# A change to a kernel

A Trainium2 kernel in raw Bass. Each change is traced through the code before it is run; then its result is given, and at the end why.

## The inputs

From the reference program:

~~~python
kernel_name = 'mk_seq_postln_d1_jaxref_r8_39df27'
_drawn_inputs = setup_inputs
def setup_inputs(seed: int=0):
    np.random.seed(seed)
    _w = jnp.asarray
    def _L0_attn_setup():
        import jax, jax.numpy as jnp
        import numpy as np
        D_MODEL = 128
        NUM_HEADS = 16
        D_K = D_MODEL // NUM_HEADS
        ROPE_THETA = 10000.0
        def _apply_rope(t):
            S, dk = (t.shape[-2], t.shape[-1])
            inv_freq = 1.0 / ROPE_THETA ** (jnp.arange(0, dk, 2) / dk)
            angles = jnp.outer(jnp.arange(S), inv_freq)
            cos = jnp.repeat(jnp.cos(angles), 2, axis=-1).astype(t.dtype)
            sin = jnp.repeat(jnp.sin(angles), 2, axis=-1).astype(t.dtype)
            t_even = t[..., 0::2]
            t_odd = t[..., 1::2]
            t_rot = jnp.stack([-t_odd, t_even], axis=-1).reshape(t.shape)
            return t * cos + t_rot * sin
        key = jax.random.key(seed)
        kx, kq, kk, kv, ko = jax.random.split(key, 5)
        B, S = (4, 256)
        std = (2.0 / (D_MODEL + D_MODEL)) ** 0.5
        def w(k):
            return jax.random.truncated_normal(k, -3.0, 3.0, (D_MODEL, D_MODEL), jnp.float32) * std
        return {'x': jax.random.normal(kx, (B, S, D_MODEL), jnp.float32), 'Wq': w(kq), 'Wk': w(kk), 'Wv': w(kv), 'Wo': w(ko)}
    _L0_attn_in = _L0_attn_setup()
    def _L0_ffn_setup():
        import jax, jax.numpy as jnp
        import numpy as np
        B, S, H, E, F = (2, 256, 128, 8, 512)
        key = jax.random.key(seed)
        k1, k2, k3, k4 = jax.random.split(key, 4)
        h = jax.random.normal(k1, (B, S, H), dtype=jnp.float32)
        Wr = jax.random.normal(k2, (H, E), dtype=jnp.float32) / np.sqrt(H)
        W1 = jax.random.normal(k3, (E, H, F), dtype=jnp.float32) / np.sqrt(H)
        W2 = jax.random.normal(k4, (E, F, H), dtype=jnp.float32) / np.sqrt(F)
        return {'h': h, 'Wr': Wr, 'W1': W1, 'W2': W2}
    _L0_ffn_in = _L0_ffn_setup()
    _d = {'L0_attn_x': _L0_attn_in['x'], 'L0_attn_Wq': _L0_attn_in['Wq'], 'L0_attn_Wk': _L0_attn_in['Wk'], 'L0_attn_Wv': _L0_attn_in['Wv'], 'L0_attn_Wo': _L0_attn_in['Wo'], 'L0_ffn_Wr': _L0_ffn_in['Wr'], 'L0_ffn_W1': _L0_ffn_in['W1'], 'L0_ffn_W2': _L0_ffn_in['W2']}
    _x0 = _d['L0_attn_x']
    _d['L0_attn_x'] = jax.random.normal(jax.random.fold_in(jax.random.key(seed), 1), (4, 1024, 128), dtype=_x0.dtype)
    del _x0
    return _d
def setup_inputs(seed=0):
    import zlib
    import numpy as np
    out = dict(_drawn_inputs(seed))
    spreads = {}
    factors = {}
    for name, (base, spread) in spreads.items():
        noise = np.random.default_rng([zlib.crc32(name.encode()), seed]).standard_normal(out[name].shape)
        drawn = base * np.exp(spread * noise) if base else spread * noise
        out[name] = jnp.asarray(drawn.astype(out[name].dtype))
    for name, factor in factors.items():
        out[name] = (out[name] * factor).astype(out[name].dtype)
    return out
~~~

## The kernel

This version passes the check below. Parts that the changes do not touch are left out, as marked.

~~~python
from contextlib import ExitStack
import numpy as np
import concourse.bass as bass
from concourse import mybir
F32 = mybir.dt.float32
BF16 = mybir.dt.bfloat16
U32 = mybir.dt.uint32
F32R = mybir.dt.float32r
ALU = mybir.AluOpType
ACT = mybir.ActivationFunctionType
AX = mybir.AxisListType
P = 128
D = 128
H = 16
DK = D // H
G = 4
NG = H // G
NEG = -3.0e38
EPS = 1e-5
# ... lines 20 to 26 left out
def score_items():
    out = []
    for half in range(2):
        for j in range(4 * half + 4):
            w = 512 - max(0, P * j - 512 * half)
# ... lines 32 to 42 stand in the diff
NE, NM = len(E_ITEMS), len(M_ITEMS)
M_HALF = sum(1 for m in M_ITEMS if m[0] == 0)
E_HALF = sum(1 for e in E_ITEMS if e[0] == 0)
DIAGONAL = [j >= 4 * half for half, j, _ in E_ITEMS]
PV_GROUPS = sorted({(half, j) for half, j, _ in E_ITEMS})
PV_LAST = [max(n for n, e in enumerate(E_ITEMS) if e[:2] == g) for g in PV_GROUPS]
GROUP_OF = [PV_GROUPS.index(e[:2]) for e in E_ITEMS]
PV_PARTS = [1 if j == 0 else GROUP_OF.count(n) for n, (_, j) in enumerate(PV_GROUPS)]
NPV = len(PV_GROUPS)
IN_SLOT = ("E", "M", "MT", "N", "P", "AT", "O", "XT", "LG", "CT", "D")
LEAD = 7
# ... lines 54 to 59 stand in the diff
def maxima_of(db, g):
    items = [("M", db, g, m) for m in range(NM)]
    return items[:M_HALF + 2] + [("MT", db, g, 0)] + items[M_HALF + 2:]
def frame(db, g, maxima, extra, start=0, stop=NE, late=0):
    e_work = [0 if e < start + late else (512 - max(0, P * j - 512 * half)) * len(heads)
# ... lines 65 to 67 left out
    steps, n = [], 0
# ... lines 69 to 76 left out
def output_steps(db, g, first):
    before = {} if first else {2: [("C", *unit_before(db, g), 1)], 4: [("N", *unit_before(db, g), 1)]}
# ... lines 79 to 81 left out
        before[1] = [("MT", db, g, 1)]
# ... lines 83 to 88 left out
        for e, steps in plan.items():
# ... lines 90 to 97 left out
def ending(db):
    one = lambda kind, m=0: (kind, db, 0, m)
    choice = [one("R", i) for i in range(CHOICE_STEPS)]
    rank = [one("K", i) for i in range(RANK_STEPS)]
# ... lines 102 to 107 left out
def laid(*units):
    return [("V", 1, g, 0) for g in units]
def numbered(steps, pad=True):
    out, n = [], 0
    if pad:
        steps = steps + [("D", 0, 0, i) for i in range(-sum(x[0] in IN_SLOT for x in steps) % SLOTS)]
    for step in steps:
        out.append((*step, n))
        n += step[0] in IN_SLOT
    return out, n
def units_2_3(last):
    if last:
        weights = {5: [("W2", 0, 0, 0)]}
        table = [("B", 0, 0, m) for m in range(TABLE_STEPS)]
        first_tiles = {2: table[:8], 3: table[8:16], 5: table[16:24], 6: table[24:],
                       9: [("BT", 0, 0, 0)] + [("LD", 0, 0, k) for k in range(LOADS_AHEAD)]}
        return (frame(0, 2, maxima_of(0, 3), merge(output_steps(0, 2, False), weights))
# ... lines 125 to 131 stand in the diff
    return (frame(1, 0, maxima_of(1, 1), merge(output_steps(1, 0, False), end0, own))
            + frame(1, 1, maxima_of(1, 2), merge(output_steps(1, 1, False), end1)))
def steps_before():
    steps = [("P", 1, 0, m) for m in (0, 3, 4)] + [("G", 1, 1, i) for i in range(SPLIT_STEPS)] + [("SQ", 1, 0, 1)]
# ... lines 136 to 142 left out
    steps += frame(1, 0, second[LEAD:], extra, start=E_HALF)
# ... lines 144 to 150 stand in the diff
             7: [one("L", 2), one("LS")], 9: [one("L", 3)], 10: [one("L", 4), one("LP")], 12: [one("L", 5)], 13: [one("L", 6)],
             14: [one("XT")], 16: [one("LG", 0)], 17: [one("LG", 1)], 23: [one("CT")]}
    choice = {18 + i: [one("R", m) for m in range(max(0, 5 * i - 2), min(5 * i + 3, CHOICE_STEPS))] for i in range(5)}
    rank = {24 + i: [one("K", 4 * i + j) for j in range(4)] for i in range(4)}
# ... lines 155 to 163 stand in the diff
    steps, n = numbered(units_2_3(True) + [("C", 0, NG - 1, 1)], pad=False)
# ... lines 165 to 171 stand in the diff
        out.append((*step, n))
        n += SLOTS if step[0] in IN_SLOT else 0
    return steps + out, len(steps)
def build(nc, x, Wq, Wk, Wv, Wo, Wr, W1, W2, cos, sin, out):
    B, S, _ = x.shape
    E, _, F = W1.shape
    NT = S // P
    FC = F // P
    T = B * NT
    BLANKS = E - 1
    NUMBERS = GROUP_TILES[0] + 1
    GROUP_T = (T - NT, NT)
    REGION = [(t + 1) * P for t in GROUP_T]
# ... lines 185 to 188 left out
    DW = D + 2
    SCALE = float(DK) ** -0.5
    assert S == 1024 and D == P and F == 512 and E == 8
    before, n_before = steps_before()
    body, n_body = steps_of_batch()
    tail, n_attention = steps_of_tail()
# ... lines 195 to 197 left out
    with ctx:
        def sb(name, shape, dt=F32):
            return ctx.enter_context(nc.sbuf_tensor(name, shape, dt))
        def sem(name):
            return ctx.enter_context(nc.semaphore(name))
        slot = [ctx.enter_context(nc.psum_tensor(f"slot{i}", [P, 2, 512], F32)) for i in range(SLOTS)]
        opsum = [ctx.enter_context(nc.psum_tensor(f"opsum{i}", [P, 512], F32)) for i in range(2)]
        ident = sb("ident", [P, P])
# ... lines 206 to 209 left out
        neg_half = sb("neg_half", [P, NT])
        blank = sb("blank", [P, E + BLANKS + 1, DW])
        counts = sb("counts", [P, NUMBERS], mybir.dt.int32)
        first_rows = sb("first_rows", [P, 2, E])
# ... lines 214 to 216 left out
        xall = sb("xall", [P, T, D])
# ... lines 218 to 222 left out
        x_rows = [nc.dram_tensor(f"x_rows{i}", (E * REGION[i] + BLANKS * P, DW), F32).ap() for i in range(2)]
        y_rows = nc.dram_tensor("y_rows", ((2 * T + E + BLANKS) * P, D), F32).ap()
# ... lines 225 to 236 left out
        rope = wide_rope[:, 0:S]
# ... lines 238 to 244 stand in the diff
        stq = [sb(f"stq{g}", [P, 2, 2, 512]) for g in range(NG)]
        stk = [early[:, 2 * S * g:2 * S * (g + 1)].rearrange("p (h k) -> p h k", h=2) for g in range(2)]
        stk += [sb(f"stk{g}", [P, 2, S])[:, :, :] for g in range(2, NG)]
# ... lines 248 to 255 left out
        res = rest[:, :].rearrange("p (t d) -> p t d", t=NT)
        sq = rope.rearrange("p (t d) -> p t d", t=NT)
# ... lines 258 to 260 left out
        rs = sb("rs", [P, 4, NT])
        row_f = sb("row_f", [P, 2, NT])
        tbl = cosT[:, 0:8 * GROUP_TILES[0]].rearrange("p (i t) -> p i t", i=8)
        x1 = (sb("x1", [P, NT, DW]), wide_rope[:, :].rearrange("p (t d) -> p t d", t=NT))
        y_of = sb("y_of", [P, 2, NT])
        xr = sb("xr", [P, 2, NT], U32)
        XB, SB, YB = 16, 4, 8
        def over(name, shape, at):
            return nc.alloc_sbuf_tensor_at(name, shape, F32, offset=at)
        yk = [over(f"yk{b}", [P, 2, NT, D], stq_at + 8 * S * b) for b in range(B)]
        xins = over("xins", [P, XB, DW], vaug_at)
        xin = [xins[:, i, :] for i in range(XB)]
# ... lines 273 to 276 left out
        stats = vraw[:, 0, 0:B * 4 * NT].rearrange("p (b i t) -> p b i t", b=B, i=4)
        x_ps = [opsum[0][:, 0:P], slot[1][:, 0, 0:P]]
        y_ps = [opsum[1][:, 0:D], slot[1][:, 1, 0:D]]
        hid_ps = [slot[0][:, i, :] for i in range(2)]
        q_dram = nc.dram_tensor("q_dram", (B, H, 2, DK, S), F32).ap()
        k_dram = nc.dram_tensor("k_dram", (B, H, 4, DK, S), F32).ap()
        x_in = sem("x_in")
        x_rest_in = sem("x_rest_in")
        ident_done = sem("ident_done")
        zeroed = [sem(f"zeroed{g}") for g in range(NG)]
# ... lines 287 to 291 left out
        vaug_done = sem("vaug_done")
        split_chain = sem("split_chain")
        parts_out = sem("parts_out")
        stack_in = [sem(f"stack_in{g}") for g in range(NG)]
# ... lines 296 to 299 left out
        osb_done = sem("osb_done")
# ... lines 301 to 310 stand in the diff
        x1_twin = sem("x1_twin")
        x1_kept = sem("x1_kept")
# ... lines 313 to 325 left out
        tile_in = [sem(f"tile_in{i}") for i in range(XB)]
# ... lines 327 to 330 left out
        hid_out = sem("hid_out")
        y_made = sem("y_made")
# ... lines 333 to 339 stand in the diff
        out_ready = sem("out_ready")
        out_stored = sem("out_stored")
        PART_STORES, STACK_LOADS = 16 * 6, 16 * 10
        N_CONSTS = 19 + 2 * NG
        UNITS = NG * B
        phase = ctx.enter_context(ExitStack())
# ... lines 346 to 356 stand in the diff
            n = next(x[4] for x in steps if x[:4] == (kind, db, g, m))
            s, used = slot_of(b, n)
            eng.wait_ge(left[s], used + 1)
        def place(heads, h, w):
            return h % 2, (h // 2) * w if len(heads) == G else 0
# ... lines 362 to 379 stand in the diff
            elif m == 1:
                eng.wait_ge(norm_chain, 4 * b + 1)
# ... lines 382 to 421 stand in the diff
            if m == 0:
                taken(eng, b, steps_with(b), "LG", 0, 0, 1)
            elif m == 2:
                eng.wait_ge(rt_exp, b + 1)
            else:
                eng.wait_ge(rt_chain, RT * b + m)
# ... lines 428 to 448 left out
            elif m == 17:
                ins = v.tensor_scalar(y_of[:, :, :], y_of[:, :, :], 1.0, float(NT * P), ALU.mult, ALU.add)
            elif m == 18:
                ins = v.tensor_tensor(rs[:, 2, :], rs[:, 0, :], rs[:, 1, :], ALU.add)
# ... lines 453 to 466 stand in the diff
                ins = v.tensor_tensor(g, before_it[:, 0], run[:, 0:NT, :], ALU.add)
# ... lines 468 to 485 stand in the diff
            elif m == 1:
                ops.tensor_scalar(parts[:, which, 0, :].bitcast(U32), rope.bitcast(U32), HIGH_BITS, None,
# ... lines 488 to 492 left out
        def _(sp):
            xv = x.rearrange("b (t p) d -> p (b t) d", p=P)
            sp.dma_start(xall[:, 0:NT, :], xv[:, 0:NT, :]).then_inc(x_in, 16)
            for dst, src in ((wq, Wq), (wk, Wk), (wv, Wv), (wo, Wo), (cosT, cos), (sinT, sin)):
                sp.dma_start(dst[:, :], src).then_inc(w_in, 16)
            sp.dma_start(xall[:, NT:, :], xv[:, NT:, :]).then_inc(x_rest_in, 16)
            sp.dma_start(wr[:, :], Wr).then_inc(wr_in, 16)
            sp.dma_start(w1s[:, :, :], W1.rearrange("e h f -> h e f")).then_inc(we_in, 16)
            def store_parts(bb, which):
                sp.wait_ge(split_chain, SPLIT_STEPS * (2 * bb + 2 - which))
                for at, part in enumerate(((0, 1), (0, 0, 1, 1))[which]):
                    sp.dma_start((q_dram, k_dram)[which][bb, :, at], parts[:, which, part, :]).then_inc(parts_out, 16)
            def load_stack(bb, g):
                sp.wait_ge(parts_out, PART_STORES * (bb + 1))
                for a in range(2):
                    heads = q_dram[bb, G * g:G * g + G].rearrange("(j a) n d s -> a (n d) j s", a=2)[a]
# ... lines 509 to 523 left out
            for i in range(2):
                for t in range(BLANKS):
                    if i == 0 and t == 0:
                        sp.wait_ge(consts, N_CONSTS)
                    at = E * REGION[i] + P * t
                    sp.dma_start(x_rows[i][at:at + P, :], blank[:, E + t, :]).then_inc(spare_in, 16)
            def row_tails(i):
                sp.wait_ge(table_done, TABLE_STEPS * (i + 1))
                for e in range(E):
                    row = sp.value_load(tinfo[i][0:1, 2, e:e + 1], min_val=REGION[i] * e, max_val=REGION[i] * (e + 1) - P)
                    sp.dma_start(x_rows[i][bass.ds(row, P), :], blank[:, e, :]).then_inc(tails_in, 16)
            def load_tile(k):
                i = group_of(k)
                if within(k) == 0:
                    sp.wait_ge(scattered, 16 * 2 * sum(GROUP_T[:i + 1]))
                    sp.wait_ge(tails_in, 16 * E * (i + 1))
                    sp.wait_ge(spare_in, 16 * 2 * BLANKS)
                if k == 0:
                    sp.wait_ge(pv_done, 1 + NPV * (UNITS - 1))
                if k >= XB:
                    sp.wait_ge(y_stored[(k - XB) % YB], 16 * ((k - XB) // YB + 1))
# ... lines 545 to 558 stand in the diff
                        store_parts(b + db, m)
                    if kind == "SK":
                        if steps is before:
                            sp.wait_ge(zeroed[g], 3)
                        else:
                            sp.wait_ge(pv_done, 1 + NPV * (NG * b + g + 1))
# ... lines 565 to 567 left out
                    if kind == "W2":
                        sp.wait_ge(pv_done, 1 + NPV * (NG * b + 2))
                        sp.dma_start(w2s[:, :, :, :], W2.rearrange("e (c p) h -> p e c h", p=P)).then_inc(w2_in, 16)
                    if kind == "BT":
                        row_tails(g)
# ... lines 573 to 584 stand in the diff
            pe.wait_ge(ident_done, 2)
            pe.wait_ge(x_in, 16)
            def pv_group(b, steps, db, g, n, part):
                half, j = PV_GROUPS[n]
# ... lines 589 to 593 left out
                if j == 0 and part == 0:
                    if half == 0:
                        pe.wait_ge(vaug_done, u + 1)
                    pe.wait_ge(osb_done, 2 * u + 1 + half)
                for h in range(G):
                    k = next(k for k in range(NE) if GROUP_OF[k] == n and h in E_ITEMS[k][2])
                    bank, col = place(E_ITEMS[k][2], h, w)
                    mm = nc.tensor.matmul(opsum[half][32 * h:32 * h + 32, 512 - w + first:512 - w + last],
                                          vaug[g][:, j, h, :], probs[k % RING][:, bank, col + first:col + last],
                                          start=(j == 0), stop=(j == 4 * half + 3), skip_group_check=True)
                if part + 1 == PV_PARTS[n]:
                    mm.then_inc(pv_done, 1)
            def fill(b, steps, kind, db, g, m, n):
                s, used = slot_of(b, n)
                ps = slot[s]
                if not (steps is before and n < SLOTS):
                    pe.wait_ge(left[s], used)
# ... lines 611 to 620 stand in the diff
                        pe.wait_ge(w_in, 96)
                        pe.wait_ge(wrot, 4)
                    if m < 5:
                        w = (wq, wqr, wk, wkr)[m - 1]
                        for c in range(2):
                            mm = nc.tensor.matmul(ps[:, c, :], w[:, :], xT[:, 512 * c:512 * c + 512],
                                                  start=True, stop=True)
                    else:
                        for t in range(NT):
                            mm = nc.tensor.matmul(at(t), xT[:, P * t:P * t + P], wv[:, :], start=True, stop=True,
                                                  skip_group_check=True)
                elif kind == "M":
                    half, i, part, keys, heads = M_ITEMS[m]
# ... lines 634 to 638 left out
                    for h in heads:
# ... lines 640 to 642 left out
                        mm = nc.tensor.matmul(ps[:, bank, col:col + keys], stq[g][rows, half, j, P * (i % 4):P * (i % 4) + P].bitcast(F32R),
# ... lines 644 to 750 left out
            def section(b, steps):
                waiting = []
                for kind, db, g, m, n in steps:
# ... lines 754 to 765 left out
                    if kind == "E":
                        while waiting:
                            wdb, wg, group, part = waiting[0]
                            item = PV_LAST[group]
                            late = part == 1
# ... lines 771 to 774 left out
                    if kind == "E":
                        if m in PV_LAST:
                            group = PV_LAST.index(m)
                            waiting += [(db, g, group, part) for part in range(PV_PARTS[group])]
# ... lines 779 to 782 left out
        def _(act):
            act.sem_inc(osb_done, 2)
            def first_weights(k):
# ... lines 786 to 788 left out
                    act.wait_ge(table_done, TABLE_STEPS * (group_of(k) + 1))
# ... lines 790 to 796 stand in the diff
                for kind, db, g, m, n in steps:
# ... lines 798 to 802 left out
                    if kind == "P" and m == 5:
                        act.wait_ge(filled[s], used + 1)
                        if steps is not before:
                            act.wait_ge(vaug_done, NG * (b + 1))
                        nc.scalar.activation(vraw[:, :, :].rearrange("p a c -> p (a c)"), flat,
                                             ACT.Copy).then_inc(left[s], 1)
                    if kind == "E":
                        half, j, heads = E_ITEMS[m]
                        if not (steps is before and g == 0 and m < RING):
                            e = m - RING
                            act.wait_ge(pv_done, 2 + NPV * (NG * (b + db) + g + e // NE) + GROUP_OF[e % NE])
# ... lines 814 to 817 left out
                    if kind == "C":
                        act.wait_ge(pv_done, 1 + NPV * (NG * (b + db) + g) + (NPV if m else 4))
# ... lines 820 to 823 left out
                    if kind == "XT":
                        act.wait_ge(x1_done, b + 1)
                        nc.scalar.activation(x1[1][:, :, 0:D], x1[0][:, :, 0:D], ACT.Copy).then_inc(x1_twin, 1)
# ... lines 827 to 829 left out
                    if kind == "T":
                        if m < ALL_TILES:
                            first_weights(m)
# ... lines 833 to 841 stand in the diff
            def stack_keys(g):
                for a in range(2):
                    ones = slice(TILE_ROWS * a + PRODUCT_ROWS, TILE_ROWS * (a + 1))
# ... lines 845 to 847 left out
            for w, r in ((wq, wqr), (wk, wkr)):
                pair = w[:, :].rearrange("p (c two) -> p c two", two=2)
                rot = r[:, :].rearrange("p (c two) -> p c two", two=2)
                nc.vector.tensor_scalar(rot[:, :, 0], pair[:, :, 1], -1.0, None, ALU.mult).then_inc(wrot, 1)
                nc.vector.tensor_copy(rot[:, :, 1], pair[:, :, 0]).then_inc(wrot, 1)
            def section(b, steps):
                for kind, db, g, m, n in steps:
# ... lines 855 to 873 left out
                    if kind == "M":
# ... lines 875 to 878 left out
                        if len(heads) == G:
                            src = ps[:, :, 0:2 * keys].rearrange("p a (j k) -> p a j k", j=2)
                            dst = out_[:, :, :, q]
                        else:
                            src = ps[:, :, 0:keys]
                            dst = out_[:, :, heads[0] // 2, q]
                        nc.vector.tensor_reduce(dst, src, AX.X, ALU.max, negate=True).then_inc(left[s], 1)
# ... lines 886 to 893 left out
                    if kind == "N":
# ... lines 895 to 899 left out
                        nc.vector.tensor_tensor(
                            attn[:, 4 * m:4 * m + 4, G * DK * g:G * DK * (g + 1)].rearrange("p t (h c) -> p t h c", h=G),
                            view[:, :, :, 0:DK], rsum[:, m, :, :].unsqueeze(3).to_broadcast([P, 4, G, DK]),
# ... lines 903 to 913 stand in the diff
                        nc.vector.tensor_copy(rt[0][:, :, :].rearrange("p t e -> p (t e)")[:, now], ps[:, 0, now]
# ... lines 915 to 917 left out
                    if kind == "CT":
                        dve.wait_ge(filled[s], used + 1)
# ... lines 920 to 926 stand in the diff
                    if kind == "B":
                        table(g, m)
                    if kind == "T":
                        if m < ALL_TILES:
                            dve.wait_ge(x_turned, m + 1)
                            nc.vector.tensor_copy(xinT[m % SB][:, :], x_ps[m % 2]).then_inc(xT_out, 1)
# ... lines 933 to 970 stand in the diff
                dve.wait_ge(left[s], used + 1)
                if half:
                    nc.vector.tensor_tensor(whole, whole, negm[:, g % 2, 2, :], ALU.min).then_inc(max_chain, 1)
                    dve.wait_ge(max_chain, 3 * u + 2)
                whole = whole.rearrange("p (a k) -> p a k", a=2)
                nc.vector.tensor_scalar(high.bitcast(U32), whole.bitcast(U32), HIGH_BITS, None, ALU.bitwise_and
# ... lines 977 to 984 stand in the diff
                n_e, rows_of = run[:, 0, :], first_rows[:, i, :]
                share, n_tiles, shift = (tbl[:, at, 0:E] for at in (0, 1, 3))
                end = tbl[:, 2, 0:E + 1]
                row, expert, tiles_over = (tbl[:, at, 0:nt] for at in (4, 6, 7))
# ... lines 989 to 995 left out
                if m == 0:
                    dve.wait_ge(rt_chain, RT * (B - 1 + i))
# ... lines 998 to 1038 left out
        def _(pool):
# ... lines 1040 to 1077 left out
            for g in range(NG):
                nc.gpsimd.memset(vaug[g][:, :, :, :], 0.0).then_inc(consts, 1)
            pool.wait_ge(consts, 19 + NG)
# ... lines 1081 to 1090 stand in the diff
            def section(b, steps):
                for kind, db, g, m, n in steps:
                    if kind == "G" and m % 2 == 0 and steps is not before:
                        if m == 0:
# ... lines 1095 to 1150 stand in the diff
def rope_tables(S):
    inv = (1.0 / 10000.0 ** (np.arange(0, DK, 2, dtype=np.float32) / np.float32(DK))).astype(np.float32)
    angles = np.outer(np.arange(S, dtype=np.float32), inv).astype(np.float32)
    lay = lambda t: np.ascontiguousarray(np.tile(np.repeat(t.astype(np.float32), 2, axis=-1).T, (H, 1)))
    return lay(np.cos(angles)), lay(np.sin(angles))
_INS = ["L0_attn_x", "L0_attn_Wq", "L0_attn_Wk", "L0_attn_Wv", "L0_attn_Wo", "L0_ffn_Wr", "L0_ffn_W1", "L0_ffn_W2"]
def kernel(**inputs):
# ... lines 1158 to 1160 left out
    B, S, _ = inputs["L0_attn_x"].shape
# ... lines 1162 to 1171 left out
~~~

## The check

Each version is built for the chip and then run in the instruction-level simulator with its race detector on. The run must end, and the outputs must be finite and agree with the reference within bounds. A version can fail by a data race, a semaphore race, a deadlock, NaN or inf, wrong values, a read of memory that it has not written, or a refusal by the build. The simulator fills memory that was never written with NaN and refuses most reads of bytes that still belong to an earlier tile.

## Change 1, to the kernel above

~~~diff
--- before.py
+++ after.py
@@ -32,11 +32,12 @@
             out += [(half, j, (0, 1, 2, 3))] if w <= 256 else [(half, j, (0, 1)), (half, j, (2, 3))]
     return out
 def max_items():
+    spans = [(i, 0, P * (i + 1)) for i in range(4)] + [(i, 1, P * (i - 3)) for i in range(4, 8)]
+    spans += [(i, 0, 512) for i in range(4, 8)]
     out = []
-    for i in range(8):
-        for part, keys in enumerate([512, P * (i - 3)] if i >= 4 else [P * (i + 1)]):
-            whole = keys <= 256
-            out += [(i // 4, i, part, keys, heads) for heads in ([(0, 1, 2, 3)] if whole else [(0, 1), (2, 3)])]
+    for i, part, keys in spans:
+        whole = keys <= 256
+        out += [(i // 4, i, part, keys, heads) for heads in ([(0, 1, 2, 3)] if whole else [(0, 1), (2, 3)])]
     return out
 E_ITEMS = score_items()
 M_ITEMS = max_items()
@@ -54,6 +55,7 @@
 M_FIXED = 220
 LN_STEPS, CHOICE_STEPS, RANK_STEPS, SPLIT_STEPS, TABLE_STEPS = 7, 22, 16, 3, 25
 N_EXPERTS = 8
+NORM_ON_DVE = (0, 1, 3, 4)
 GROUP_TILES = [2 * 24 + N_EXPERTS - 1, 2 * 8 + N_EXPERTS - 1]
 ALL_TILES = sum(GROUP_TILES)
 LOADS_AHEAD = 10
@@ -125,7 +127,7 @@
                 + frame(0, 3, [], merge(output_steps(0, 3, False), first_tiles)))
     return (frame(0, 2, maxima_of(0, 3), merge(output_steps(0, 2, False), projection_plan()))
             + frame(0, 3, maxima_of(1, 0), merge(output_steps(0, 3, False), {
-                0: [("SK", 1, 1, 0)], 6: laid(0), 7: laid(1), 8: laid(2), 10: [("SK", 1, 2, 0)]}), late=4))
+                0: [("SK", 1, 1, 0)], 6: laid(0), 7: laid(1), 8: laid(2), 10: [("SK", 1, 2, 0)]}), late=2))
 def units_0_1():
     end0, end1 = ending(0)
     own = {6: [("SK", 1, 3, 0)], 8: laid(3)}
@@ -144,7 +146,7 @@
     steps += frame(1, 1, maxima_of(1, 2), output_steps(1, 1, False))
     return numbered(steps)
 def steps_of_batch():
-    return numbered([("X", 1, 0, 0)] + units_2_3(False) + units_0_1())
+    return numbered(units_2_3(False) + units_0_1())
 def beside_tiles(one):
     z = lambda b, *ms: [("Z", 0, b, m) for m in ms]
     chain = {0: [("N", 0, NG - 1, 1)], 2: [one("AT")], 4: [one("O", 0)], 5: [one("O", 1)], 6: [one("L", 0), one("L", 1)],
@@ -155,9 +157,9 @@
     table = {28 + i: [("B", 0, 1, m) for m in range(4 * i, min(4 * i + 4, TABLE_STEPS))] for i in range(7)}
     scatter = {28 + t: [one("S", t)] for t in range(16)}
     load = {k: [("LD", 0, 0, k + LOADS_AHEAD)] for k in range(ALL_TILES - LOADS_AHEAD)}
-    sums = {57: z(0, 0), 60: z(0, 1) + z(1, 0), 62: z(0, 2), 63: z(0, 3, 4) + z(1, 1) + z(2, 0), 64: z(0, 5, 6), 65: z(1, 2),
-            66: z(0, 7, 8) + z(2, 1), 67: z(1, 3, 4), 68: z(0, 9) + z(1, 5, 6), 69: z(0, 10, 11), 70: z(1, 7, 8), 71: z(2, 2),
-            72: z(1, 9) + z(2, 3, 4), 73: z(1, 10, 11), 74: z(2, 5, 6), 75: z(2, 7, 8), 76: z(2, 9), 78: z(2, 10, 11)}
+    sums = {57: z(0, 0), 60: z(1, 0), 62: z(0, 1), 63: z(0, 2, 3) + z(2, 0), 64: z(0, 4, 5), 65: z(1, 1), 66: z(0, 6, 7, 8),
+            67: z(1, 2, 3), 68: z(0, 9, 10), 69: z(1, 4, 5), 70: z(2, 1), 71: z(1, 6, 7, 8), 72: z(2, 2, 3), 73: z(1, 9, 10),
+            74: z(2, 4, 5), 75: z(2, 6, 7, 8), 76: z(2, 9, 10)}
     return merge(chain, choice, rank, table, {35: [("BT", 0, 1, 0)]}, scatter, load, sums)
 def steps_of_tail():
     one = lambda kind, m=0: (kind, 0, 0, m)
@@ -165,7 +167,9 @@
     beside, end = beside_tiles(one), []
     for k in range(ALL_TILES + 2):
         end += [("T", 0, 0, k)] + beside.get(k, [])
-    end += [("Z", 0, 3, m) for m in range(12)]
+    halves = [("Z", half, 3, m) for m in range(2) for half in range(2)]
+    halves += [("Z", 0, 3, 2), ("Z", 0, 3, 3), ("Z", 0, 3, 4), ("Z", 0, 3, 5), ("Z", 1, 3, 2), ("Z", 1, 3, 3), ("Z", 1, 3, 4), ("Z", 1, 3, 5)]
+    end += halves + [("Z", half, 3, m) for half in range(2) for m in range(6, 11)]
     n += (SLOTS - 1 - n) % SLOTS
     out = []
     for step in end:
@@ -238,7 +242,6 @@
         rest = sb("rest", [P, S])
         parts = sb("parts", [P, 2, 2, S])
         vraw = sb("vraw", [P, NT, D])
-        xnext = vraw
         vaug_at = nc.sbuf_base
         vaug = [sb(f"vaug{g}", [P, NT, G, 32]) for g in range(NG)]
         stq_at = nc.sbuf_base
@@ -301,10 +304,6 @@
         norm_chain = sem("norm_chain")
         dve_recip = sem("dve_recip")
         max_chain = sem("max_chain")
-        pool_settled = sem("pool_settled")
-        dve_settled = sem("dve_settled")
-        act_settled = sem("act_settled")
-        xnext_done = sem("xnext_done")
         ln_sq = sem("ln_sq")
         ln_var = sem("ln_var")
         ln_pow = sem("ln_pow")
@@ -333,7 +332,6 @@
         y_out = sem("y_out")
         y_stored = [sem(f"y_stored{i}") for i in range(YB)]
         yk_in = [sem(f"yk_in{b}") for b in range(B)]
-        summed = sem("summed")
         mixed = sem("mixed")
         squared = sem("squared")
         sq_summed = sem("sq_summed")
@@ -346,11 +344,11 @@
         block = phase.enter_context(nc.Block())
         def sections(eng, do):
             do(-1, before)
-            with eng.Fori(0, B - 1) as b:
+            for b in range(B - 1):
                 do(b, body)
             do(B - 1, tail)
         def slot_of(b, n):
-            if isinstance(b, int) and b < 0:
+            if b < 0:
                 return n % SLOTS, n // SLOTS
             return n % SLOTS, n_before // SLOTS + n // SLOTS + b * (n_body // SLOTS)
         def taken(eng, b, steps, kind, db, g, m):
@@ -362,18 +360,16 @@
         def width(half, j):
             return 512 - max(0, P * j - 512 * half)
         def tokens(b):
-            return slice(NT * b, NT * b + NT) if isinstance(b, int) else bass.ds(b * NT, NT)
+            return slice(NT * b, NT * b + NT)
         def bc(s_):
             return s_.unsqueeze(2).to_broadcast([P, s_.shape[1], D])
-        def norm_squares(pool, settled, k, y, sq):
+        def norm_squares(pool, k, y, sq):
             pool.wait_ge(norm_chain, 4 * k + 3)
-            settled()
             nc.gpsimd.tensor_tensor(sq, y, y, ALU.mult).then_inc(ln_sq, 1)
-        def norm_power(pool, settled, k):
+        def norm_power(pool, k):
             pool.wait_ge(ln_var, k + 1)
-            settled()
             nc.gpsimd.tensor_tensor(stat[:, 3, :], stat[:, 0, :], neg_half[:, :], ALU.pow).then_inc(ln_pow, 1)
-        def layer_norm(eng, v, settled, b, m):
+        def layer_norm(eng, v, b, m):
             if m == 0:
                 taken(eng, b, steps_with(b), "O", 0, 0, 1)
                 v.tensor_reduce(stat[:, 0, :], res, AX.X, ALU.add).then_inc(norm_chain, 1)
@@ -382,40 +378,36 @@
                 v.tensor_scalar(stat[:, 1, :], stat[:, 0, :], 1.0 / D, 0.0, ALU.mult, ALU.add).then_inc(norm_chain, 1)
             elif m == 2:
                 eng.wait_ge(norm_chain, 4 * b + 2)
-                settled()
                 v.tensor_tensor(res, res, bc(stat[:, 1, :]), ALU.subtract).then_inc(norm_chain, 1)
             elif m == 3:
                 eng.wait_ge(ln_sq, b + 1)
                 v.tensor_reduce(stat[:, 2, :], sq, AX.X, ALU.add).then_inc(norm_chain, 1)
             elif m == 4:
                 eng.wait_ge(norm_chain, 4 * b + 4)
-                settled()
                 v.tensor_scalar(stat[:, 0, :], stat[:, 2, :], 1.0 / D, EPS, ALU.mult, ALU.add).then_inc(ln_var, 1)
             elif m == 5:
                 eng.wait_ge(ln_pow, b + 1)
                 eng.wait_ge(x1_free, b + 1)
-                settled()
                 v.tensor_tensor(x1[0][:, :, 0:D], res, bc(stat[:, 3, :]), ALU.mult).then_inc(x1_done, 1)
             else:
                 eng.wait_ge(x1_done, b + 1)
-                settled()
                 v.tensor_copy(xall[:, tokens(b), :], x1[0][:, :, 0:D]).then_inc(x1_kept, 1)
+        def part_of(i, half):
+            return slice(0, NT) if i < B - 1 else slice(NT // 2 * half, NT // 2 * (half + 1))
         def steps_with(b):
-            return tail if isinstance(b, int) else body
+            return tail if b == B - 1 else body
         def over_experts(s_):
             return s_.unsqueeze(2).to_broadcast([P, s_.shape[1], E])
         def over_tiles(s_):
             return s_.unsqueeze(1).to_broadcast([P, NT, E])
-        def fold(eng, v, settled, b, m, out_, in_, scratch, op):
-            if isinstance(b, int):
+        def fold(eng, v, b, m, out_, in_, scratch, op):
+            if b == B - 1:
                 return v.tensor_reduce(out_, in_, AX.X, op)
             four, two = scratch[:, :, 0:4], scratch[:, :, 4:6]
             v.tensor_tensor(four, in_[:, :, 0:4], in_[:, :, 4:8], op).then_inc(folded, 1)
             eng.wait_ge(folded, 2 * (FOLDS * b + m) + 1)
-            settled()
             v.tensor_tensor(two, four[:, :, 0:2], four[:, :, 2:4], op).then_inc(folded, 1)
             eng.wait_ge(folded, 2 * (FOLDS * b + m) + 2)
-            settled()
             return v.tensor_tensor(out_, two[:, :, 0], two[:, :, 1], op)
         def choose(eng, v, b, m):
             cut, ex, _, cand, tmp = (x[:, :, :] for x in rt)
@@ -453,14 +445,13 @@
             elif m == 19:
                 ins = v.reciprocal(rs[:, 3, :], rs[:, 2, :])
             else:
-                ins = v.tensor_tensor(x1[m - 20][:, :, D + 1], rs[:, m - 20, :], rs[:, 3, :], ALU.mult)
+                ins = v.scalar_tensor_tensor(x1[m - 20][:, :, D + 1], rs[:, m - 20, :], 2.0, rs[:, 3, :], ALU.mult, ALU.mult)
             ins.then_inc(rt_chain, 1)
-        def rank(eng, v, settled, b, m):
+        def rank(eng, v, b, m):
             cut, ex, g, cand, tmp = (x[:, :, :] for x in rt)
             if m == 0:
                 taken(eng, b, steps_with(b), "CT", 0, 0, 0)
             eng.wait_ge(rt_chain, RT * b + CHOICE_STEPS + m)
-            settled()
             if m < NT:
                 ins = v.tensor_tensor(run[:, m + 1, :], run[:, m, :], before_it[:, 1, m, :], ALU.add)
             elif m == 8:
@@ -468,18 +459,18 @@
             elif m == 9:
                 ins = v.tensor_copy(run[:, 0, :], run[:, NT, :])
             elif m == 10:
-                ins = v.tensor_tensor(cand, g, over_tiles(first_rows[:, int(isinstance(b, int)), :]), ALU.add)
+                ins = v.tensor_tensor(cand, g, over_tiles(first_rows[:, int(b == B - 1), :]), ALU.add)
             elif m == 11:
                 ins = v.tensor_tensor(ex, cand, cut, ALU.mult)
             elif m == 12:
                 ins = v.tensor_tensor(g, cand, tmp, ALU.mult)
             elif m in (13, 14):
-                ins = fold(eng, v, settled, b, m - 13, row_f[:, m - 13, :], ex if m == 13 else g, cand, ALU.add)
+                ins = fold(eng, v, b, m - 13, row_f[:, m - 13, :], ex if m == 13 else g, cand, ALU.add)
             else:
                 ins = v.tensor_copy(xr[:, :, :], row_f[:, :, :])
             ins.then_inc(rt_chain, 1)
         def split_step(eng, ops, bb, which, m):
-            if m or not which or not isinstance(bb, int):
+            if m or not which or bb:
                 eng.wait_ge(split_chain, SPLIT_STEPS * (2 * bb + 1 - which) + m)
             if m == 0:
                 ops.tensor_tensor(rope, tcos[:, :], tsin[:, :], ALU.add).then_inc(split_chain, 1)
@@ -545,14 +536,15 @@
                 row = sp.value_load(tinfo[i][0:1, 1, within(k):within(k) + 1], min_val=0,
                                     max_val=E * REGION[i] + (BLANKS - 1) * P)
                 sp.dma_start(xin[k % XB], x_rows[i][bass.ds(row, P), :]).then_inc(tile_in[k % XB], 16)
-            def load_sums(b):
-                tiles = ALL_TILES if b == B - 1 else GROUP_TILES[0]
-                for i in range(YB):
-                    sp.wait_ge(y_stored[i], 16 * len(range(i, tiles, YB)))
+            def load_sums(i, half):
+                tiles = ALL_TILES if i == B - 1 else GROUP_TILES[0]
+                for k in range(YB):
+                    sp.wait_ge(y_stored[k], 16 * len(range(k, tiles, YB)))
+                now = part_of(i, half)
                 for k in range(2):
-                    at = (k * T + b * NT) * P
-                    sp.dma_start(yk[b][:, k], y_rows[at:at + NT * P].rearrange("(t p) d -> p t d", p=P)
-                                 ).then_inc(yk_in[b], 16)
+                    at = (k * T + i * NT) * P
+                    sp.dma_start(yk[i][:, k, now], y_rows[at + P * now.start:at + P * now.stop].rearrange("(t p) d -> p t d", p=P)
+                                 ).then_inc(yk_in[i], 16)
             def section(b, steps):
                 for kind, db, g, m, n in steps:
                     if kind == "SQ":
@@ -573,12 +565,13 @@
                     if kind == "LD":
                         load_tile(m)
                     if kind == "Z" and m == 0:
-                        load_sums(g)
-                    if kind == "Z" and m == 11:
-                        sp.wait_ge(out_ready, g + 1)
-                        sp.dma_start(out[g].rearrange("(t p) d -> p t d", p=P), yk[g][:, 1]).then_inc(out_stored, 16)
+                        load_sums(g, db)
+                    if kind == "Z" and m == 10:
+                        now = part_of(g, db)
+                        sp.wait_ge(out_ready, g + db + 1)
+                        sp.dma_start(out[g].rearrange("(t p) d -> p t d", p=P)[:, now], yk[g][:, 1, now]).then_inc(out_stored, 16)
             sections(sp, section)
-            sp.wait_ge(out_stored, 16 * B)
+            sp.wait_ge(out_stored, 16 * (B + 1))
         @block.tensor
         def _(pe):
             pe.sem_inc(pv_done, 1)
@@ -611,10 +604,9 @@
                 at = lambda t: ps[:, t // 4, P * (t % 4):P * (t % 4) + P]
                 if kind == "P" and m == 0:
                     for t in range(NT):
-                        src = xall[:, t, :] if steps is before else xnext[:, t, :]
-                        if steps is not before and t == 0:
-                            pe.wait_ge(xnext_done, b + 1)
-                        mm = nc.tensor.transpose(at(t), src, ident[:, :])
+                        if b + db == 1 and t == 0:
+                            pe.wait_ge(x_rest_in, 16)
+                        mm = nc.tensor.transpose(at(t), xall[:, NT * (b + db) + t, :], ident[:, :])
                 elif kind == "P":
                     if m == 3:
                         taken(pe, b, steps, "P", 1, 0, 0)
@@ -790,7 +782,6 @@
                 e = act.value_load(tinfo[group_of(k)][0:1, 0, within(k):within(k) + 1], min_val=0, max_val=E - 1)
                 if k >= SB:
                     act.wait_ge(hid_made, k - SB + 1)
-                    act.sem_inc(act_settled, 1)
                 nc.scalar.activation(w1e[k % SB], w1s[:, bass.ds(e, 1), :].rearrange("p e f -> p (e f)"),
                                      ACT.Copy).then_inc(w1_there, 1)
             def section(b, steps):
@@ -833,9 +824,9 @@
                         if m >= 2:
                             act.wait_ge(hid_made, m - 1)
                             nc.scalar.activation(hid[(m - 2) % SB], hid_ps[m % 2], ACT.Relu).then_inc(hid_out, 1)
-                    if kind == "Z" and m == 6:
-                        act.wait_ge(mixed, 4 * g + 4)
-                        nc.scalar.activation(yk[g][:, 0], yk[g][:, 1], ACT.Square).then_inc(squared, 1)
+                    if kind == "Z" and m == 5:
+                        act.wait_ge(mixed, 4 * (g + db) + 4)
+                        nc.scalar.activation(yk[g][:, 0, part_of(g, db)], yk[g][:, 1, part_of(g, db)], ACT.Square).then_inc(squared, 1)
             sections(act, section)
         @block.vector
         def _(dve):
@@ -903,11 +894,11 @@
                             ALU.mult).then_inc(left[s], 1)
                     if kind == "O":
                         dve.wait_ge(filled[s], used + 1)
-                        now = slice(NT * b + 4 * m, NT * b + 4 * m + 4) if isinstance(b, int) else bass.ds(b * NT + 4 * m, 4)
+                        now = slice(NT * b + 4 * m, NT * b + 4 * m + 4)
                         nc.vector.tensor_tensor(res[:, 4 * m:4 * m + 4, :], ps[:, m, :].rearrange("p (c d) -> p c d", d=D),
                                                 xall[:, now, :], ALU.add).then_inc(left[s], 1)
-                    if kind == "L" and (steps is tail or m in (0, 1, 3)):
-                        layer_norm(dve, nc.vector, settled, b, m)
+                    if kind == "L" and (steps is tail or m in NORM_ON_DVE):
+                        layer_norm(dve, nc.vector, b, m)
                     if kind == "LG":
                         dve.wait_ge(filled[s], used + 1)
                         now = slice(4 * E * m, 4 * E * m + 4 * E)
@@ -920,7 +911,7 @@
                         nc.vector.tensor_copy(before_it[:, :, :, :].rearrange("p w t e -> p (w t e)"),
                                               ps[:, 0, 0:2 * NT * E]).then_inc(left[s], 1)
                     if kind == "K" and steps is tail:
-                        rank(dve, nc.vector, settled, b, m)
+                        rank(dve, nc.vector, b, m)
                     if kind == "D":
                         dve.wait_ge(filled[s], used + 1)
                         dve.sem_inc(left[s], 1)
@@ -933,38 +924,39 @@
                         if m >= 2:
                             scale_y(m - 2)
                     if kind == "Z":
-                        sum_up(g, m)
+                        sum_up(g, db, m)
             def scale_y(k):
                 dve.wait_ge(y_made, k + 1)
                 if k >= YB:
                     dve.wait_ge(y_stored[k % YB], 16 * (k // YB))
-                nc.vector.tensor_scalar(y[k % YB], y_ps[k % 2], xin[k % XB][:, D + 1:D + 2], None, ALU.mult
-                                        ).then_inc(y_out, 1)
-            def sum_up(i, m):
+                nc.vector.scalar_tensor_tensor(y[k % YB], y_ps[k % 2], xin[k % XB][:, D + 1:D + 2], xin[k % XB][:, 0:D],
+                                               ALU.mult, ALU.add).then_inc(y_out, 1)
+            def sum_up(i, half, m):
                 v = nc.vector
-                total = yk[i][:, 1]
-                if m == 2:
-                    dve.wait_ge(summed, i + 1)
-                    v.tensor_tensor(total, total, yk[i][:, 0], ALU.add).then_inc(mixed, 1)
+                now, n = part_of(i, half), i + half
+                total, square = yk[i][:, 1, now], yk[i][:, 0, now]
+                if m == 1:
+                    dve.wait_ge(yk_in[i], 32 * (half + 1))
+                    v.tensor_tensor(total, total, square, ALU.add).then_inc(mixed, 1)
+                elif m == 2:
+                    dve.wait_ge(mixed, 4 * n + 1)
+                    v.tensor_reduce(stats[:, i, 0, now], total, AX.X, ALU.add).then_inc(mixed, 1)
                 elif m == 3:
-                    dve.wait_ge(mixed, 4 * i + 1)
-                    v.tensor_reduce(stats[:, i, 0, :], total, AX.X, ALU.add).then_inc(mixed, 1)
+                    dve.wait_ge(mixed, 4 * n + 2)
+                    v.tensor_scalar(stats[:, i, 1, now], stats[:, i, 0, now], 1.0 / D, None, ALU.mult).then_inc(mixed, 1)
                 elif m == 4:
-                    dve.wait_ge(mixed, 4 * i + 2)
-                    v.tensor_scalar(stats[:, i, 1, :], stats[:, i, 0, :], 1.0 / D, None, ALU.mult).then_inc(mixed, 1)
-                elif m == 5:
-                    dve.wait_ge(mixed, 4 * i + 3)
-                    v.tensor_tensor(total, total, bc(stats[:, i, 1, :]), ALU.subtract).then_inc(mixed, 1)
+                    dve.wait_ge(mixed, 4 * n + 3)
+                    v.tensor_tensor(total, total, bc(stats[:, i, 1, now]), ALU.subtract).then_inc(mixed, 1)
+                elif m == 6:
+                    dve.wait_ge(squared, n + 1)
+                    v.tensor_reduce(stats[:, i, 2, now], square, AX.X, ALU.add).then_inc(sq_summed, 1)
                 elif m == 7:
-                    dve.wait_ge(squared, i + 1)
-                    v.tensor_reduce(stats[:, i, 2, :], yk[i][:, 0], AX.X, ALU.add).then_inc(sq_summed, 1)
-                elif m == 8:
-                    dve.wait_ge(sq_summed, i + 1)
-                    v.tensor_scalar(stats[:, i, 0, :], stats[:, i, 2, :], 1.0 / D, EPS, ALU.mult, ALU.add
+                    dve.wait_ge(sq_summed, n + 1)
+                    v.tensor_scalar(stats[:, i, 0, now], stats[:, i, 2, now], 1.0 / D, 4 * EPS, ALU.mult, ALU.add
                                     ).then_inc(ln_var, 1)
-                elif m == 10:
-                    dve.wait_ge(ln_pow, B + i + 1)
-                    v.tensor_tensor(total, total, bc(stats[:, i, 3, :]), ALU.mult).then_inc(out_ready, 1)
+                elif m == 9:
+                    dve.wait_ge(ln_pow, B + n + 1)
+                    v.tensor_tensor(total, total, bc(stats[:, i, 3, now]), ALU.mult).then_inc(out_ready, 1)
             def split_max(b, u, g, half, s, used):
                 whole = negm[:, g % 2, half, :]
                 high, low = (mparts[:, g % 2, half, :, part, :] for part in range(2))
@@ -977,8 +969,6 @@
                                         ).then_inc(max_chain, 1)
                 dve.wait_ge(max_chain, 3 * u + (3 if half else 1))
                 nc.vector.tensor_tensor(low, whole, high, ALU.subtract).then_inc(max_split, 1)
-            def settled():
-                dve.sem_inc(dve_settled, 1)
             def table(i, m):
                 v = nc.vector
                 nt, region = GROUP_TILES[i], float(REGION[i])
@@ -1081,10 +1071,7 @@
             for g in range(NG):
                 nc.gpsimd.memset(vaug[g][:, :, :, DK:DK + 1], 1.0).then_inc(consts, 1)
             pool.wait_ge(consts, N_CONSTS)
-            def settled():
-                pool.sem_inc(pool_settled, 1)
             def lay_v(g):
-                settled()
                 nc.gpsimd.tensor_copy(vaug[g][:, :, :, 0:DK],
                                       vraw[:, :, G * DK * g:G * DK * (g + 1)].rearrange("p t (h c) -> p t h c", h=G)
                                       ).then_inc(vaug_done, 1)
@@ -1095,56 +1082,44 @@
                             taken(pool, b, steps, "P", 1, 0, 2 * g + 2)
                             pool.wait_ge(parts_out, PART_STORES * (b + db))
                         split_step(pool, nc.gpsimd, b + db, g, m)
-                    if kind == "X":
-                        pool.wait_ge(x_rest_in, 16)
-                        pool.wait_ge(vaug_done, NG * (b + 1))
-                        settled()
-                        nc.gpsimd.tensor_copy(xnext[:, :, :], xall[:, tokens(b + 1), :]).then_inc(xnext_done, 1)
                     if kind == "V":
                         if (steps is before or steps is body) and g == 0:
                             taken(pool, b, steps, "P", 1, 0, 5)
                         if steps is not before:
                             pool.wait_ge(pv_done, 1 + NPV * (NG * b + g + 1))
                         lay_v(g)
-                    if kind == "L" and steps is body and m not in (0, 1, 3):
-                        layer_norm(pool, nc.gpsimd, settled, b, m)
+                    if kind == "L" and steps is body and m not in NORM_ON_DVE:
+                        layer_norm(pool, nc.gpsimd, b, m)
                     if kind == "LS":
-                        norm_squares(pool, settled, b, res, sq)
+                        norm_squares(pool, b, res, sq)
                     if kind == "LP":
-                        norm_power(pool, settled, b)
+                        norm_power(pool, b)
                     if kind == "K" and steps is body:
-                        rank(pool, nc.gpsimd, settled, b, m)
+                        rank(pool, nc.gpsimd, b, m)
                     if kind == "S":
                         if m == 0:
                             pool.wait_ge(rt_chain, RT * b + RT)
-                            settled()
                             pool.wait_ge(x1_twin, b + 1)
-                            settled()
                         t, k = m // 2, m % 2
                         nc.gpsimd.indirect_dma_start(
-                            x_rows[int(isinstance(b, int))], bass.IndirectOffsetOnAxis(ap=xr[:, k, t:t + 1], axis=0), x1[k][:, t, :], None
+                            x_rows[int(b == B - 1)], bass.IndirectOffsetOnAxis(ap=xr[:, k, t:t + 1], axis=0), x1[k][:, t, :], None
                         ).then_inc(scattered, 16)
                     if kind == "F":
                         pool.wait_ge(scattered, 16 * 2 * NT * (b + 1))
                         pool.sem_inc(x1_free, 1)
                     if kind == "T" and m >= 2:
                         send_y(m - 2)
-                    if kind == "Z" and m == 1:
-                        pool.wait_ge(yk_in[g], 32)
-                        pool.wait_ge(x1_kept, g + 1)
-                        nc.gpsimd.tensor_tensor(yk[g][:, 0], yk[g][:, 0], xall[:, tokens(g), :], ALU.add).then_inc(summed, 1)
-                    if kind == "Z" and m == 9:
-                        pool.wait_ge(ln_var, B + g + 1)
-                        nc.gpsimd.tensor_tensor(stats[:, g, 3, :], stats[:, g, 0, :], neg_half[:, :], ALU.pow
+                    if kind == "Z" and m == 8:
+                        now = part_of(g, db)
+                        pool.wait_ge(ln_var, B + g + db + 1)
+                        nc.gpsimd.tensor_tensor(stats[:, g, 3, now], stats[:, g, 0, now], neg_half[:, now], ALU.pow
                                                 ).then_inc(ln_pow, 1)
             def send_y(k):
                 pool.wait_ge(y_out, k + 1)
-                settled()
                 nc.gpsimd.indirect_dma_start(
                     y_rows, bass.IndirectOffsetOnAxis(ap=xin[k % XB][:, D:D + 1].bitcast(U32), axis=0), y[k % YB], None
                 ).then_inc(y_stored[k % YB], 16)
             pool.wait_ge(run_zero, 1)
-            settled()
             sections(pool, section)
         phase.close()
         attention.close()
~~~

### Trace

1. The hunks in order.
   - `max_items`: same tuples, with the half 1 part 1 items now before part 0 (`negm`, slots).
   - `NORM_ON_DVE` adds m=4 (`stat`, `ln_var`).
   - `late=2`: score maxima start earlier in unit 3.
   - "X" step and `xnext` removed (`vraw`, `xall`, `x_rest_in`).
   - `sums` and the tail's "Z" list: eleven steps, batch 3 in two halves.
   - Semaphores `*_settled`, `xnext_done`, `summed` removed.
   - `Fori` becomes a Python loop; `isinstance` tests become numbers.
   - Router weight doubled; `scale_y` adds `xin[:, 0:D]`; EPS becomes `4 * EPS`.
   - `load_sums`, the out DMA, `sum_up`, the ACT square and the Pool power take a half (`yk`, `yk_in`, `stats`, `mixed`, `squared`, `ln_var`, `ln_pow`, `out_ready`).

2. Max order. Half 0 gives 1+1+2+2 = 6 items. Part 1 gives 1+1+2+2 = 6 and part 0 gives 8, so NM stays 20 and M_HALF 6. The pairs (part 0, 512) and (part 1, P*(i-3)) are those of the old enumerate. Half 0 still comes first, so "MT" 0 at M_HALF+2 follows its inputs. The row selecting `out_` is left out; nothing printed contradicts it.

3. Does `late=2` let PE wait on a stack whose load sits behind PE itself? Lines of `projection_plan` are left out. The printed loads ask for earlier units only: `pv_done, 1 + NPV * (NG * b + g + 1)`, so g=1 needs unit 1, finished before unit 3. No cycle shows in the printed lines.

4. Transposes without `xnext`. `xall[:, NT * (b + db) + t, :]`: before has b+db = 0; body b=0,1,2 reads batches 1, 2, 3. The rest of x is waited for by `if b + db == 1 and t == 0: pe.wait_ge(x_rest_in, 16)`, and PE passes that point before batches 2 and 3. Only L step 6 of batch b writes `xall` there, and only batch b's own tiles, an iteration after their transposes. `vraw` now has one writer, P m=5, under `act.wait_ge(vaug_done, NG * (b + 1))`: 4 at b=0, met by the four lays of the before section. Closed.

5. `Fori` unrolled. `range(B - 1)` does b=0..2 and then the tail b=3. `b == B - 1` picks the tail exactly as an int b ≥ 0 used to, and `split_step`'s `not which or bb` skips its wait only at bb=0, which=1, where the old wait value was 0 as well. Closed.

6. Layer norm m=4 on DVE. It waits `norm_chain, 4 * b + 4`, the count of steps 0 to 3 of batch b, then increments `ln_var`, which Pool's `norm_power` waits for at b+1. Closed. Removing `settled()` drops bare `sem_inc` lines; each real `wait_ge` remains except those of the deleted X and old Z Pool steps, whose reads of `xnext` and `xall` went too.

7. `scale_y`. Each of a token's two rows becomes 2·w·y + x, so their sum is 2·(x + w0·y0 + w1·y1). Doubling the input multiplies variance by 4, so `4 * EPS` gives the same normalised result. One PSUM tensor input (`y_ps`) and one SBUF tensor input is within the Trainium skill's PSUM page rule of at most one PSUM tensor input. `xin[k % XB]` is reloaded only after `y_stored[(k - XB) % YB]`, which follows this read. Closed.

8. `sum_up` for batches 0 to 2. n = 0, 1, 2. In `sums`, z(0, 1..4) ends at k=64 with `mixed` = 4; z(1,1) at 65 makes 5 and z(1,4) at 69 makes 8; z(2,1) at 70 makes 9 and z(2,4) at 74 makes 12. Batches never interleave on `mixed`, so `4 * n + j` names the right increment.

9. Loads of batch 3. The list `halves` begins (half 0, m 0), (half 1, m 0), (half 0, m 1), (half 1, m 1). SP issues four DMAs on `yk_in[3]` with no wait on that semaphore between the pairs. DVE's half 0 asks `dve.wait_ge(yk_in[i], 32 * (half + 1))`, that is 32. Can half 1's DMAs supply part of the 32? The Trainium skill's DMA page says in-flight transfers sharing a semaphore can fill each other's count, and completion is not FIFO per issuing engine. So 32 does not prove half 0 landed. This is a possible early pass, visible as a semaphore race or an unordered read; it depends on the order in which transfers complete.

10. `mixed` for batch 3, by hand. The list goes on with half 0 m 2,3,4,5, then half 1 m 2,3,4,5. `mixed` stands at 12.
    - Half 0 m=1 increments to 13.
    - Half 1 m=1 increments to 14.
    - Half 0 m=2 waits 4·3+1 = 13, reduces into `stats[:, 3, 0, 0:4]`, increments to 15.
    - Half 0 m=3 waits 14, already supplied by half 1 m=1, and reads `stats[:, 3, 0, 0:4]`, whose write is signalled only by 15.
    - Half 0 m=4 waits 15, supplied by m=2, yet reads `stats[:, 3, 1, 0:4]` from m=3, signalled by 16.
    - ACT's square for half 0: `act.wait_ge(mixed, 4 * (g + db) + 4)` = 16, supplied by m=3. It reads `yk[3][:, 1, 0:4]`, which m=4 subtracts in place and signals only by 17.

11. Does anything else order these? On DVE there is only queue order, and the Trainium skill's VectorE page says the drain does not make a same-engine read after write safe. For ACT there is no other wait: nothing in the m=5 branch refers to m=4's increment. DVE's in-place subtraction and ACT's read of the same bytes may run together. The count is short by one because half 1's m=1 was moved ahead of half 0's m=2, while `4 * n + j` supposes all four increments of n come before those of n+1.

12. Remaining places. Half 1's m=2 waits 17, reached after half 0's m=4; m=3 waits 18, its own m=2; m=4 waits 19; ACT waits 20. All correct. `squared`, `sq_summed`, `ln_var` and `ln_pow` advance once per n in order, with half 0's 6 to 10 before half 1's. `out_ready, g + db + 1` gives 4 and 5, and the last wait `16 * (B + 1)` matches five stores. The `stats` slices stay in 8 columns.

13. Weighing. The off-by-one on `mixed` is present on every schedule: DVE reads its own unsignalled statistics, and ACT squares `yk[3]` while DVE may still be centring it. The shared `yk_in[3]` comes slightly earlier and could be named a semaphore race, but it rests on DMA completion order. The forecast is a data race in the final sums of batch 3, with the semaphore race as the main rival.

Verdict before the run: it fails with a data race (chance of passing: 5 in 100).

### Result

The version failed with a semaphore race.

~~~text
SemaphoreRace: DVE (I-15935) waits for semaphore $184 yk_in3 >= 32, which can be met by SP (I-1840) (incremented it to 16), SP (I-1841) (incremented it to 32) and also by SP (I-1850) (incremented it to 48), SP (I-1851) (incremented it to 64): on hardware the wait may pass after either.
~~~

## Trying a fix

Step 9 found it: I-1840 and I-1841 are half 0's loads, I-1850 and I-1851 half 1's, all counted on yk_in3, so 32 does not name half 0. Each half needs its own semaphore. Step 10's short `mixed` count is the same slip and is mended by order.

~~~diff
--- before.py
+++ after.py
@@ -168,6 +168,6 @@
     for k in range(ALL_TILES + 2):
         end += [("T", 0, 0, k)] + beside.get(k, [])
-    halves = [("Z", half, 3, m) for m in range(2) for half in range(2)]
-    halves += [("Z", 0, 3, 2), ("Z", 0, 3, 3), ("Z", 0, 3, 4), ("Z", 0, 3, 5), ("Z", 1, 3, 2), ("Z", 1, 3, 3), ("Z", 1, 3, 4), ("Z", 1, 3, 5)]
+    halves = [("Z", half, 3, 0) for half in range(2)]
+    halves += [("Z", half, 3, m) for half in range(2) for m in range(1, 6)]
     end += halves + [("Z", half, 3, m) for half in range(2) for m in range(6, 11)]
     n += (SLOTS - 1 - n) % SLOTS
@@ -332,5 +332,5 @@
         y_out = sem("y_out")
         y_stored = [sem(f"y_stored{i}") for i in range(YB)]
-        yk_in = [sem(f"yk_in{b}") for b in range(B)]
+        yk_in = [sem(f"yk_in{n}") for n in range(B + 1)]
         mixed = sem("mixed")
         squared = sem("squared")
@@ -545,5 +545,5 @@
                     at = (k * T + i * NT) * P
                     sp.dma_start(yk[i][:, k, now], y_rows[at + P * now.start:at + P * now.stop].rearrange("(t p) d -> p t d", p=P)
-                                 ).then_inc(yk_in[i], 16)
+                                 ).then_inc(yk_in[i + half], 16)
             def section(b, steps):
                 for kind, db, g, m, n in steps:
@@ -937,5 +937,5 @@
                 total, square = yk[i][:, 1, now], yk[i][:, 0, now]
                 if m == 1:
-                    dve.wait_ge(yk_in[i], 32 * (half + 1))
+                    dve.wait_ge(yk_in[n], 32)
                     v.tensor_tensor(total, total, square, ALU.add).then_inc(mixed, 1)
                 elif m == 2:
~~~

Each of the five loads of sums now has a semaphore that only its two DMAs raise, to exactly 32. Half 0 takes `mixed` from 12 to 16 before half 1 takes it to 20, so every `4 * n + j` names its own increment. One semaphore is added where the change removed several. The remaining risk is a race elsewhere in the unrolled loop that the first message hid, or an increment of `mixed` ordered only by DVE's queue. Chance of passing: 84 in 100.

The patched version passed the check.

The run confirms both changes together on the simulator only; the patched version was not run on a chip. Separate semaphores cure the reported fault. No run tested the reordered `halves` alone, but the printed waits bear it out. Both halves still load first; given up is half 1's m=1 sum standing ahead of half 0's later steps. Between the halves, `mixed` now goes by DVE's queue order.

## Why change 1 failed

A wait for at least a count that DMAs in flight raise is safe from another DMA's uncounted increment only if that increment is ordered after the wait, or after the increments that the wait counted. Half 1's loads were ordered after neither. Before the change each batch had one pair of DMAs on its own semaphore, and Pool waited for the pair's full 32.

The Trainium skill's DMA page reports stale reads on trn2 from two in-flight DMAs on one semaphore. DVE could therefore add rows of `yk[3]` that have not landed, so a run on a chip could give wrong values, though this kernel was not run on one.

The second fault, on `mixed`, has another rule: a count of the form `4 * n + j` names a step only if all four increments of one n come before the first of the next. Before the change each batch was summed whole, so that held.

The trace in hindsight. Step 9 found the reported fault exactly, asking whether half 1's DMAs could supply part of the 32. Step 13 then ranked it second because it "rests on DMA completion order". That assumed the race detector needs the bad order to occur. The message's own wording, "on hardware the wait may pass after either", needs only the possibility, which is there on every schedule. Half 0's m=1 also precedes the m=3 and m=4 steps blamed instead.

The recount of steps 10 and 11 holds, and it is a second real fault; how the checker would name it was not run. The patched version does not have it, because `for half in range(2) for m in range(1, 6)` queues half 0's four `mixed` increments before half 1's first. Step 4's statement that `vraw` has one writer is also too wide: `stats` is a view of `vraw` that the tail's sums write, though the reported fault does not rest on it. Step 6's account of the removed waits is wrong too. PE's `pe.wait_ge(xnext_done, b + 1)` and DVE's `dve.wait_ge(summed, i + 1)` also went, and the Pool X step wrote `xnext` and did not read it. The reported fault does not rest on that either.

To carry over. When a load is split into parts that stay on one semaphore, check whether a later part's DMAs are ordered neither after a wait for an intermediate count nor after the increments that this wait counts. If so, rank it as certain to be refused, whatever order the DMAs happen to complete in.
